# A change to a kernel

A Trainium2 kernel in raw Bass. Each change is traced through the code before it is run; then its result is given, and at the end why.

## The inputs

From the reference program:

~~~python
kernel_name = 'mk_lm_tower_d1_tok_ids1024_r4_3bb9a3'
~~~

The reference program's inputs, by name, type and shape:

~~~text
x: int32 [8, 256]
L0_tok_emb: float32 [7500, 256]
L0_tok_attn_w: float32 [4, 4, 256, 256]
L0_tok_attn_b: float32 [4, 4, 256]
L0_tok_ln_a: float32 [4, 2, 256]
L0_tok_ln_b: float32 [4, 2, 256]
L0_tok_w1: float32 [4, 256, 1024]
L0_tok_b1: float32 [4, 1024]
L0_tok_w2: float32 [4, 1024, 256]
L0_tok_b2: float32 [4, 256]
L0_tok_norm_a: float32 [256]
L0_tok_norm_b: float32 [256]
L0_attn_gamma: float32 [256]
L0_attn_w_qkv: float32 [256, 3072]
L0_attn_w_out: float32 [1024, 256]
L0_attn_pm_k: float32 [16, 16, 64]
L0_attn_pm_v: float32 [16, 16, 64]
L0_ffn_gate_w: float32 [256, 16]
L0_ffn_gate_b: float32 [16]
L0_ffn_ew1: float32 [16, 256, 512]
L0_ffn_ew3: float32 [16, 256, 512]
L0_ffn_ew2: float32 [16, 512, 256]
L0_ffn_sw1: float32 [2, 256, 512]
L0_ffn_sw3: float32 [2, 256, 512]
L0_ffn_sw2: float32 [2, 512, 256]
~~~

## The kernel

This version passes the check below. Parts that the changes do not touch are left out, as marked.

~~~python
import concourse.bass as bass
from concourse import mybir
from contextlib import ExitStack
import numpy as np
F32 = mybir.dt.float32
I32 = mybir.dt.int32
U32 = mybir.dt.uint32
ALU = mybir.AluOpType
ACT = mybir.ActivationFunctionType
AX = mybir.AxisListType
P = 128
B, S, D = 8, 256, 256
NT = S // P
KD = D // P
# ... lines 15 to 20 left out
INNER = HEADS2 * DH2
CT = INNER // P
KEYS2 = PM + P
LN_EPS, RMS_EPS = 1e-5, 1e-6
E, TOPK, HID, SHARED = 16, 2, 512, 2
N = B * S
CAP = -(-(N * TOPK * 5) // (E * 4))
HT = HID // P
# ... lines 29 to 33 left out
    def __init__(self, sem, per, credit=0):
        self.sem, self.per, self.credit = sem, per, credit
# ... lines 36 to 38 left out
    def up(self, ins, by=1):
        ins.then_inc(self.sem, by)
        self.n += by
    def wait(self, eng, n=None, t=None):
# ... lines 43 to 46 left out
class SecondNorm:
# ... lines 48 to 65 left out
    def step(self, nc, dve, chain, held, h, normab, s, n):
# ... lines 67 to 90 left out
        if n == 2:
            chain.wait(dve)
            chain.up(nc.vector.tensor_tensor(h[:, s], h[:, s], normab[:, 0:1, :].to_broadcast((P, NT, D)), ALU.mult))
            chain.wait(dve)
            chain.up(nc.vector.tensor_tensor(h[:, s], h[:, s], normab[:, 1:2, :].to_broadcast((P, NT, D)), ALU.add))
# ... lines 96 to 107 left out
def embed_and_encoder(nc, io, h, ident, weights, wqkv, wout, norm, normab, gamma, pmk, w_yT, w_qT0, w_kT0):
# ... lines 109 to 111 left out
    with ctx:
        sb = lambda name, shape, dt=F32: ctx.enter_context(nc.sbuf_tensor(name, shape, dt))
        pb = lambda name, shape: ctx.enter_context(nc.psum_tensor(name, shape, F32))
        sem = lambda name: ctx.enter_context(nc.semaphore(name))
        cols = [sb(f"cols{i}", [P, COLS]) for i in range(2)]
        rows = [sb(f"rows{i}", [P, 3, D]) for i in range(2)]
        wqkvo = [w[:, 0:2048].rearrange("p (t k n) -> p t k n", t=4, k=KD) for w in weights]
        w1 = [w[:, 2048:4096].rearrange("p (k n) -> p k n", k=KD) for w in weights]
        w2 = [w[:, 4096:6144].rearrange("p (k n) -> p k n", k=FT) for w in weights]
# ... lines 121 to 148 left out
        scratch = sb("scratch", [P, 9])
        bank = [pb(f"bank{i}", [P, 512]) for i in range(8)]
        order = []
# ... lines 152 to 156 left out
        def use(u, b):
            if u[0] == "w" or 0 <= u[0] < JOBS:
                order.append((u, b))
# ... lines 160 to 180 left out
        place = {u: (b, sum(x == b for _, x in order[:n])) for n, (u, b) in enumerate(order)}
# ... lines 182 to 190 left out
        s_free = [sem(f"s_free{i}") for i in range(8)]
# ... lines 192 to 195 left out
        def acquire(pe, u):
            b, n = place[u]
            pe.wait_ge(s_free[b], n + 1)
            return bank[b]
        def filled(ins, u):
            ins.then_inc(s_full[place[u][0]], 1)
        def take(eng, u):
            b, n = place[u]
            eng.wait_ge(s_full[b], n + 1)
            return bank[b]
        def release(ins, u):
            ins.then_inc(s_free[place[u][0]], 1)
        def evacuated(eng, u):
            b, n = place[u]
            eng.wait_ge(s_free[b], n + 2)
        real = lambda j: 0 <= j < JOBS
        buf = lambda j: (j // B) % 2
        block = ctx.enter_context(nc.Block(no_gpsimd_drain=True))
        @block.sync
        def _(sp):
            sp.dma_start(idx[:], io["idx"]).then_inc(s_idx, 16)
            sp.dma_start(pe_sb[:], io["pe"]).then_inc(s_const, 16)
            sp.dma_start(ident[:], io["ident"]).then_inc(s_const, 16)
            sp.dma_start(cols[0][:], io["cols"][0]).then_inc(s_w[0], 16)
            sp.wait_ge(s_gather[0], 16 * NT)
            sp.dma_start(weights[0][:, 0:1024], io["wtok"][0, :, 0:1024]).then_inc(s_w[0], 16)
            sp.dma_start(qmask[:], io["qmask"]).then_inc(s_w[0], 16)
            sp.dma_start(weights[0][:, 1024:2048], io["wtok"][0, :, 1024:2048]).then_inc(s_rest, 16)
            sp.dma_start(rows[0][:], io["rows"][0].partition_broadcast(P)).then_inc(s_rest, 16)
            evacuated(sp, (0, "k"))
            sp.dma_start(weights[0][:, 2048:], io["wtok"][0, :, 2048:]).then_inc(s_wf[0], 16)
            for l in range(1, L):
                evacuated(sp, ((l - 1) * B - 1 if l >= 2 else 0, "down", 1))
                sp.dma_start(weights[l % 2][:, 0:2048], io["wtok"][l, :, 0:2048]).then_inc(s_w[l % 2], 16)
                sp.dma_start(cols[l % 2][:], io["cols"][l]).then_inc(s_w[l % 2], 16)
                sp.dma_start(rows[l % 2][:], io["rows"][l].partition_broadcast(P)).then_inc(s_w[l % 2], 16)
                sp.dma_start(weights[l % 2][:, 2048:], io["wtok"][l, :, 2048:]).then_inc(s_wf[l % 2], 16)
            sp.dma_start(normab[:], io["normab"].partition_broadcast(P)).then_inc(s_w2c, 16)
            sp.dma_start(gamma[:], io["gamma"]).then_inc(s_w2c, 16)
            sp.dma_start(pmk[:], io["pmk"]).then_inc(s_w2c, 16)
            sp.dma_start(wqkv[:], io["wqkv"]).then_inc(s_w2, 16)
            sp.dma_start(wout[:], io["wout"]).then_inc(s_w2, 16)
        @block.gpsimd
        def _(pool):
# ... lines 240 to 258 left out
            for j in range(JOBS + 1):
# ... lines 260 to 264 left out
                if j == JOBS - 4:
                    norm.root(nc, pool, expo, 0, 0)
                if j == JOBS - 2:
                    norm.root(nc, pool, expo, 1, 1)
                if real(j - 1):
                    root(2, j - 1)
                if j == JOBS - 4:
                    norm.root(nc, pool, expo, 0, 1)
                if j == JOBS - 3:
                    norm.root(nc, pool, expo, 1, 0)
        @block.tensor
        def _(pe):
            pe.wait_ge(s_const, 32)
            def transposed(u, src, ready, n):
                g = acquire(pe, u)
                pe.wait_ge(ready, n)
                for k in range(KD):
                    for i in range(NT):
                        last = pe.transpose(g[:, k * S + i * P:k * S + i * P + P],
                                            src[:, i, k * P:(k + 1) * P], ident[:])
# ... lines 285 to 294 left out
            def feature_major(j, name, n):
                if not real(j):
                    return
                if name == "q":
                    evacuated(pe, (j, "yT"))
# ... lines 300 to 319 left out
            def project_out(j):
                if real(j):
                    evacuated(pe, (j, "o"))
                    token_major(j, "wo", oT, 3)
            def scores(j, c):
                if not real(j):
                    return
                if c == 0:
                    evacuated(pe, (j, "q"))
                    evacuated(pe, (j, "k"))
# ... lines 330 to 338 left out
            def turn_probs(j, c, n):
# ... lines 340 to 342 left out
                evacuated(pe, (j, "S", 4 * c + n))
                p = probs[(4 * c + n) % 8]
                for x in range(2):
                    for kb in range(NT):
                        last = pe.transpose(g[:, (NT * x + kb) * P:(NT * x + kb + 1) * P], p[:, x, kb * P:(kb + 1) * P], ident[:])
                filled(last, (j, "pt", 4 * c + n))
            def pv(j, c):
                if not real(j):
                    return
                if c == 0:
                    acquire(pe, (j, "o"))
                    evacuated(pe, (j, "v"))
                for n in (2, 3):
                    evacuated(pe, (j, "pt", 4 * c + n))
                qt, ch = c // 2, c % 2
                for x in range(2):
                    for kb in range(NT):
                        for n in range(4):
                            out = bank[6][32 * n:32 * n + 32, ch * S + qt * P:ch * S + (qt + 1) * P]
# ... lines 362 to 365 left out
            def ffn_up(j, i):
                if not real(j):
                    return
                if i == 0:
                    evacuated(pe, (j, "y2T"))
# ... lines 371 to 379 left out
            def ffn_down(j, i):
                if not real(j):
                    return
                if i == 0:
                    for n in (0, 2, 3):
                        evacuated(pe, (j, "up", n))
# ... lines 386 to 390 left out
            def second(u):
                _, n, i = u
                g = acquire(pe, u)
                if n == "yT":
                    pe.wait_ge(norm.s_yn, 1)
                    for k in range(KD):
                        for i in range(NT):
                            last = pe.transpose(g[:, k * S + i * P:k * S + i * P + P], norm.yn[:, i, k * P:(k + 1) * P], ident[:])
                    return filled(last, u)
                if n == "q" and i == 0:
                    pe.wait_ge(s_w2, 32)
                    evacuated(pe, ("w", "yT", 0))
                for x in range(2):
                    m = "qk".index(n) * CT + 2 * i + x
                    for k in range(KD):
                        last = pe.matmul(g[:, x * S:(x + 1) * S], wqkv[:, k, m * P:(m + 1) * P],
                                         w_yT[:, k, :], start=(k == 0), stop=(k == KD - 1))
                filled(last, u)
            def idle(n, x=0):
                z = v[x][:].rearrange("p i n x d -> p (i n x d)")
                for _ in range(n):
                    pe.matmul(bank[6][:], z[:, 0:P], z[:, 512:1024], start=True, stop=True)
# ... lines 413 to 470 left out
        @block.scalar
        def _(act):
# ... lines 473 to 483 left out
            def exps(j, c, n):
# ... lines 485 to 488 left out
                g = bank[place[j, "S", u][0]]
# ... lines 490 to 494 left out
            def copy_pt(j, c, n):
# ... lines 496 to 499 left out
                release(nc.scalar.activation(pts[(4 * c + n) % 8][:], g[:].rearrange("p (x k s) -> p x k s", x=2, k=NT), ACT.Copy), u)
            def r_out(j):
# ... lines 502 to 504 left out
                release(nc.scalar.activation(rT[:], g[:], ACT.Copy), (j, "rT"))
# ... lines 506 to 522 left out
            def second_out(u):
# ... lines 524 to 527 left out
                if n == "yT":
                    act.wait_ge(s_w2c, 48)
                    for k in range(KD):
                        last = nc.scalar.activation(w_yT[:, k, :], g[:, k * S:(k + 1) * S], ACT.Copy, scale=gamma[:, k:k + 1])
                else:
                    last = nc.scalar.activation(w_qT0[:, 2 * i:2 * i + 2, :], g[:].rearrange("p (x s) -> p x s", x=2),
                                                ACT.Copy, scale=float(DH2 ** -0.5))
# ... lines 535 to 568 left out
        @block.vector
        def _(dve):
            for i in range(8):
                nc.vector.memset(scratch[:, i:i + 1], 0.0).then_inc(s_free[i], 1)
# ... lines 573 to 586 left out
            def after_held():
                step.wait(dve)
                step.up(nc.vector.memset(scratch[:, 8:], 0.0))
# ... lines 590 to 655 left out
            def recips(j):
                if not real(j):
                    return
                evacuated(dve, (j, "S", 15))
# ... lines 660 to 663 left out
            def o_norm(j):
                if not real(j):
                    return
                evacuated(dve, (j, "rT"))
# ... lines 668 to 676 left out
            def attended(j):
# ... lines 678 to 682 left out
                evacuated(dve, (j, "wo"))
            def fed_forward(j, i):
# ... lines 685 to 689 left out
                evacuated(dve, u)
# ... lines 691 to 699 left out
            def second_norm(s, n):
                if n == 2:
                    dve.wait_ge(s_w2c, 48)
                norm.step(nc, dve, step, scratch[:, 8:], h, normab, s, n)
            def second_q_out(u):
                i = u[2]
                g = take(dve, u)
                release(nc.vector.tensor_scalar(w_qT0[:, 2 * i:2 * i + 2, :], g[:].rearrange("p (x s) -> p x s", x=2),
                                                float(DH2 ** -0.5), None, ALU.mult), u)
            def second_k_out(i):
                u = ("w", "k", i)
                g = take(dve, u)
                release(nc.vector.tensor_copy(w_kT0[:, 2 * i:2 * i + 2, :, PM:],
# ... lines 713 to 719 left out
            for j in range(JOBS + 2):
                for c in range(GROUPS):
# ... lines 722 to 763 left out
                    if (j, c) == (JOBS - 1, 0):
                        for w in range(NT):
                            nc.vector.tensor_copy(w_kT0[:, :, w, 0:PM], pmk[:, :, 0, :])
# ... lines 767 to 772 left out
def attention_and_shared(nc, io, h, ident, weights, wqkv, wout, norm, normab, gamma, pmk, w_yT, w_qT0, w_kT0,
                         loads, XS, half_of, sem, block):
    T16 = B * NT
    GR = 4 * B
    UP = SHARED * HT
# ... lines 778 to 786 left out
    with ctx:
# ... lines 788 to 791 left out
        yT = w_yT
        qT = [w_qT0, sb("w_qT1", [P, CT, S])]
        kT = [w_kT0, sb("w_kT1", [P, CT, NT, KEYS2])]
# ... lines 795 to 802 left out
        scratch = sb("w_scratch", [P, 9])
# ... lines 804 to 828 left out
        before = sb("before", [P, P])
# ... lines 830 to 844 left out
        shared = weights[1][:].rearrange("p (s n) -> p s n", s=SHARED)
        w1 = [shared[:, e, 0:KD * HID].rearrange("p (k n) -> p k n", k=KD) for e in range(SHARED)]
        w3 = [shared[:, e, KD * HID:2 * KD * HID].rearrange("p (k n) -> p k n", k=KD) for e in range(SHARED)]
        w2 = [shared[:, e, 2 * KD * HID:].rearrange("p (k n) -> p k n", k=HT) for e in range(SHARED)]
        silu = [sb(f"silu{i}", [P, S]) for i in range(4)]
        gT = [weights[0][:, 2048 * a:2048 * (a + 1)].rearrange("p (k s) -> p k s", k=UP) for a in range(2)]
        bank = [ctx.enter_context(nc.psum_tensor(f"w_bank{i}", [P, 512], F32)) for i in range(8)]
# ... lines 852 to 857 left out
        order = []
        def use(u, b):
            order.append((u, b))
# ... lines 861 to 905 left out
        ring = 0
        for q in range(EARLY, PAIRS * SLOTS):
            t, n = divmod(q, SLOTS)
            if n < 2 * UP:
                use(("up", t) + divmod(n, UP), ring % 7)
                ring += 1
            elif (n - 2 * UP) % 4 == 0:
                use(("down", t, (n - 2 * UP) // 4), ring % 7)
                ring += 1
            if q == LAST_X:
                use(("xT", B - 1), ring % 7)
                ring += 1
            if q == LAST_LG:
                use(("lg", B - 1), ring % 7)
                ring += 1
            if q == KEYS_AT:
                use(("search",), 7)
        place = {u: (b, sum(x == b for _, x in order[:n])) for n, (u, b) in enumerate(order)}
        assert len(place) == len(order)
        s_full = [sem(f"w_full{i}") for i in range(8)]
        s_free = [sem(f"w_free{i}") for i in range(8)]
# ... lines 927 to 931 left out
        def acquire(pe, u):
            b, n = place[u]
            pe.wait_ge(s_free[b], n + 1)
            return bank[b]
        def filled(ins, u):
            ins.then_inc(s_full[place[u][0]], 1)
        def take(eng, u):
            b, n = place[u]
            eng.wait_ge(s_full[b], n + 1)
            return bank[b]
        def release(ins, u):
            ins.then_inc(s_free[place[u][0]], 1)
        def evacuated(eng, u):
            b, n = place[u]
            eng.wait_ge(s_free[b], n + 2)
        @block.sync
        def _(sp):
# ... lines 949 to 954 left out
            sp.dma_start(half_of[:], io["half_of"]).then_inc(s_gconst, 16)
            sp.dma_start(weights[1][:], io["shared"].rearrange("p s n -> p (s n)")).then_inc(s_shared, 16)
            sp.wait_ge(s_zero, 2)
            for r in range(0, E * CAP, 4 * P):
# ... lines 959 to 961 left out
            evacuated(sp, ("v", B - 1, 3))
            for e in range(2):
                loads.up(sp, e)
                loads.down(sp, e)
            sp.wait_ge(loads.s_scat, 16 * TOPK * T16)
            for e in range(2):
                loads.places(sp, e)
        @block.gpsimd
        def _(pool):
# ... lines 971 to 975 left out
            for a in range(2):
                pool.wait_ge(s_expo, 2 + a)
                nc.gpsimd.memset(loads.rows[a][64:P, CAP // P, 0:D], 0.0).then_inc(s_expo, 1)
# ... lines 979 to 982 left out
            for s in range(B + 1):
                if seq(s + 2):
                    norm.root(nc, pool, expo, s + 2, 0)
                if seq(s - 1) and s < B:
                    gate_root(s - 1)
                if seq(s + 2):
                    norm.root(nc, pool, expo, s + 2, 1)
            gate_root(B - 1)
            pool.wait_ge(s_zero, 2 + 16 * (E * CAP // (4 * P)))
            begin = {8: ("down", PAIRS - 2, 1)}
            begin.update({14 + 6 * i: ("up", PAIRS - 1) + divmod(4 + 5 * i, UP) for i in range(3)})
            for k in range(TOPK):
                pool.wait_ge(s_slots, k + 1)
                for j in range(T16):
                    if T16 * k + j in begin:
                        evacuated(pool, begin[T16 * k + j])
                    pool.indirect_dma_start(XS, bass.IndirectOffsetOnAxis(ap=slot_u[k][:, j:j + 1], axis=0), x_all[:, j, :], None,
                                            bounds_check=E * CAP - 1, oob_is_err=False).then_inc(loads.s_scat, 16)
        @block.tensor
        def _(pe):
# ... lines 1003 to 1016 left out
            def turn_probs(G, part):
# ... lines 1018 to 1022 left out
                if part < 2:
                    for n in range(4):
                        last = pe.transpose(g[:, n * P:(n + 1) * P], p[:, PM:, 4 * part + n], ident[:])
                else:
                    last = pe.transpose(g[:, 0:P], p[:, 0:PM, :].rearrange("p e n -> p (e n)"), ident[:])
                filled(last, u)
            def pv(G):
# ... lines 1030 to 1032 left out
                if half == 0:
                    evacuated(pe, ("v", G // 4, 2 * w))
                    evacuated(pe, ("v", G // 4, 2 * w + 1))
                o = acquire(pe, ("o", G))
                for part in (1, 2):
                    evacuated(pe, ("pt", G, part))
# ... lines 1039 to 1045 left out
            def y_T(s):
                u = ("yT", s)
                g = acquire(pe, u)
                pe.wait_ge(norm.s_yn, s + 1)
                for k in range(KD):
                    for i in range(NT):
                        last = pe.transpose(g[:, k * S + i * P:k * S + i * P + P], norm.yn[:, i, k * P:(k + 1) * P], ident[:])
                filled(last, u)
            def project(n, s, i):
                u = (n, s, i)
                if n == "q" and i == 0:
                    evacuated(pe, ("yT", s))
                g = acquire(pe, u)
                if n in "qk":
                    for x in range(2):
                        m = "qk".index(n) * CT + 2 * i + x
                        for k in range(KD):
                            last = pe.matmul(g[:, x * S:(x + 1) * S], wqkv[:, k, m * P:(m + 1) * P],
                                             yT[:, k, :], start=(k == 0), stop=(k == KD - 1))
                else:
                    w, half = divmod(i, 2)
                    for k in range(KD):
                        last = pe.matmul(g[:], yT[:, k, w * P:(w + 1) * P],
                                         wqkv[:, k, 2 * INNER + half * 512:2 * INNER + (half + 1) * 512],
                                         start=(k == 0), stop=(k == KD - 1))
                filled(last, u)
            def project_out(s, i):
                u = ("wo", s, i)
                g = acquire(pe, u)
                for half in range(2):
                    evacuated(pe, ("o", 4 * s + 2 * i + half))
                for k in range(CT):
                    last = pe.matmul(g[:, 0:D], oT[:, k, i * P:(i + 1) * P], wout[:, k, :], start=(k == 0), stop=(k == CT - 1))
                filled(last, u)
            def x_T(s):
# ... lines 1081 to 1083 left out
                for k in range(KD):
                    for i in range(NT):
                        last = pe.transpose(g[:, k * S + i * P:k * S + i * P + P], x_all[:, s * NT + i, k * P:(k + 1) * P], ident[:])
                filled(last, u)
            def logits(s):
# ... lines 1089 to 1092 left out
                evacuated(pe, ("xT", s))
# ... lines 1094 to 1099 left out
            def up(u):
                _, t, a, i = u
                e, m = divmod(i, HT)
# ... lines 1103 to 1109 left out
            def down(t, a, i, part):
                u = ("down", t, a)
                if i == 0 and part == 0:
                    acquire(pe, u)
                    evacuated(pe, ("up", t, a, UP - 1))
                g = bank[place[u][0]]
                for k in range(HALF * part, HALF * (part + 1)):
                    e, m = divmod(k, HT)
                    last = pe.matmul(g[:, i * D:(i + 1) * D], gT[a][:, k, i * P:(i + 1) * P], w2[e][:, m, :],
# ... lines 1119 to 1172 left out
            def selection(q):
                if q == KEYS_AT:
# ... lines 1175 to 1177 left out
                    for x in range(2):
                        last = pe.transpose(sps[:, x * P:(x + 1) * P], kv[:, x, :], ident[:])
# ... lines 1180 to 1192 left out
                if n == 7:
                    pe.wait_ge(s_tail, 4)
                    for x in range(2):
                        last = pe.transpose(sps[:, x * P:(x + 1) * P], slots[:, x, :], ident[:])
                    last.then_inc(s_off, 1)
            sps = bank[7]
# ... lines 1199 to 1210 left out
        @block.scalar
        def _(act):
            def exps(G, j):
# ... lines 1214 to 1216 left out
                g = bank[place["S", G, j][0]]
# ... lines 1218 to 1222 left out
            def copy_pt(G, part):
# ... lines 1224 to 1228 left out
                release(nc.scalar.activation(pts[:, to:to + n, :], g[:, 0:n * P].rearrange("p (n s) -> p n s", n=n), ACT.Copy), u)
            def o_out(G):
# ... lines 1231 to 1234 left out
                release(nc.scalar.activation(oT[:, 4 * half:4 * half + 4, w * P:(w + 1) * P],
                                             g[:].rearrange("p (m s) -> p m s", m=4), ACT.Copy), ("o", G))
            def q_out(s, i):
                if seq(s):
                    u = ("q", s, i)
                    g = take(act, u)
                    release(nc.scalar.activation(qT[s % 2][:, 2 * i:2 * i + 2, :], g[:].rearrange("p (x s) -> p x s", x=2),
                                                 ACT.Copy, scale=float(DH2 ** -0.5)), u)
            def v_out(s, i):
                if seq(s):
# ... lines 1245 to 1247 left out
                    release(nc.scalar.activation(v[:, w, half * 512:(half + 1) * 512], g[:], ACT.Copy), u)
            def y_out(s):
                if seq(s):
                    u = ("yT", s)
                    g = take(act, u)
                    for k in range(KD):
                        last = nc.scalar.activation(yT[:, k, :], g[:, k * S:(k + 1) * S], ACT.Copy, scale=gamma[:, k:k + 1])
                    release(last, u)
            def x_out(s):
                if seq(s):
                    u = ("xT", s)
                    if s == 0:
                        act.wait_ge(s_zero, 2 + 16 * (E * CAP // (4 * P)))
                    g = take(act, u)
                    release(nc.scalar.activation(xT[:, :, s * S:(s + 1) * S], g[:].rearrange("p (k s) -> p k s", k=KD), ACT.Copy), u)
            def logits_out(s):
                if seq(s):
                    u = ("lg", s)
                    g = take(act, u)
                    release(nc.scalar.activation(logit[:, NT * s:NT * s + NT, :], g[:, 0:NT * E].rearrange("p (t e) -> p t e", e=E),
                                                 ACT.Copy), u)
# ... lines 1269 to 1274 left out
            def silus(u):
# ... lines 1276 to 1278 left out
                if n >= 4:
                    evacuated(act, upper(n - 4))
# ... lines 1281 to 1284 left out
            def stored(t):
                for a in range(2):
                    s = 2 * t + a
                    evacuated(act, ("down", t, a))
                    act.dma_start(io["out"].rearrange("(s i p) d -> s p i d", p=P, i=NT)[s], h[:, s]).then_inc(loads.s_base, 16)
# ... lines 1290 to 1343 left out
        @block.vector
        def _(dve):
            for i in range(8):
                nc.vector.memset(scratch[:, i:i + 1], 0.0).then_inc(s_free[i], 1)
            step = Tally(s_step, 0)
            held = scratch[:, 8:9]
            step.up(nc.vector.memset(ones[:], 1.0))
            step.up(nc.vector.memset(found[:], -1))
            for w in range(NT):
                last = nc.vector.tensor_copy(kT[1][:, :, w, 0:PM], pmk[:, :, 0, :])
# ... lines 1354 to 1373 left out
            def norm_probs(G):
# ... lines 1375 to 1377 left out
                evacuated(dve, ("S", G, 3))
# ... lines 1379 to 1381 left out
            def normalise(s, n):
                if seq(s):
                    norm.step(nc, dve, step, held, h, normab, s, n)
# ... lines 1385 to 1395 left out
            def gate_stats(s):
                if seq(s):
                    evacuated(dve, ("wo", s, 1))
# ... lines 1399 to 1415 left out
            def choose(s, part):
# ... lines 1417 to 1419 left out
                if part == 0:
                    evacuated(dve, ("lg", s))
# ... lines 1422 to 1446 left out
            def up_out(u):
# ... lines 1448 to 1450 left out
                g = bank[place[u][0]]
                release(nc.vector.tensor_tensor(gT[a][:, i, :], g[:, S:2 * S], silu[n % 4][:], ALU.mult), u)
# ... lines 1453 to 1500 left out
            sps = bank[7]
            def search(q):
# ... lines 1503 to 1508 left out
                if SEARCH_AT <= q < RANK_AT:
                    at = q - SEARCH_AT
                    dve.wait_ge(s_tot, at + 1)
                    do(nc.vector.tensor_scalar(passed[:], sps[:, 0:1], float(CAP) - 0.5, -1.0, ALU.is_gt, ALU.mult))
# ... lines 1513 to 1526 left out
            def rank(q):
# ... lines 1528 to 1530 left out
                    do(nc.vector.tensor_scalar(eq, keysT, found[:].bitcast(F32), None, ALU.is_equal))
                    do(nc.vector.tensor_scalar(asg, keysT, NEG, None, ALU.is_gt))
                if n == 1:
                    dve.wait_ge(s_off, 1)
                    do(nc.vector.tensor_scalar(need[:], sps[:, 0:1], -1.0, float(CAP), ALU.mult, ALU.add))
                    ranked(eq)
                if n == 3:
                    offsets(2)
                    for x in range(2):
                        last = nc.vector.tensor_scalar(run[:, x, :], run[:, x, :], off[:, x:x + 1], need[:, 0:1], ALU.add, ALU.is_le)
                    do(last)
                    do(nc.vector.tensor_tensor(eq, eq, run, ALU.mult))
                    do(nc.vector.tensor_tensor(keep, gt, eq, ALU.add))
                    do(nc.vector.tensor_tensor(keep, keep, asg, ALU.mult))
                    ranked(keep)
                if n == 6:
                    offsets(3)
                    for x in range(2):
                        last = nc.vector.tensor_scalar(run[:, x, :], run[:, x, :], off[:, x:x + 1], base[:, 0:1], ALU.add, ALU.add)
                    do(last)
                    do(nc.vector.tensor_tensor(run, run, keep, ALU.mult))
                    nc.vector.tensor_scalar(slots, run, float(E * CAP), None, ALU.add).then_inc(s_tail, 1)
                if n == 8:
                    dve.wait_ge(s_off, 4)
                    do(nc.vector.tensor_copy(slotm[:], sps[:, 0:2 * P].rearrange("p (t e) -> p t e", e=E)))
                    for k in range(TOPK):
                        do(nc.vector.tensor_tensor(work[:], slotm[:], pick[k][:], ALU.mult))
                        do(nc.vector.tensor_reduce(slotf[:], work[:], AX.X, ALU.add))
                        nc.vector.tensor_copy(slot_u[k][:], slotf[:]).then_inc(s_slots, 1)
                        dve.wait_ge(s_slots, k + 1)
            def down_out(t, a):
                u = ("down", t, a)
                g = take(dve, u)
                release(nc.vector.scalar_tensor_tensor(out=h[:, 2 * t + a], in0=g[:].rearrange("p (i d) -> p i d", i=NT),
                                                       scalar=1.0 / SHARED, in1=h[:, 2 * t + a], op0=ALU.mult, op1=ALU.add), u)
            gate_stats(B - 1)
            for q in range(EARLY, PAIRS * SLOTS):
                t, n = divmod(q, SLOTS)
                search(q)
                rank(q)
                if n < 2 * UP:
                    up_out(("up", t) + divmod(n, UP))
                elif n % 4 == 3:
                    down_out(t, (n - 2 * UP) // 4)
                if q == EARLY:
                    gate_norm(B - 1)
                if q == LAST_LG:
                    choose(B - 1, 0)
# ... lines 1579 to 1585 stand in the diff
        self.rows = [sb(f"xrows{a}", [P, -(-CAP // P), ROW]) for a in range(2)]
        self.s_up = [sem(f"e_up{a}") for a in range(2)]
        self.s_down = [sem(f"e_down{a}") for a in range(2)]
        self.s_rows = [sem(f"e_rows{a}") for a in range(2)]
        self.s_scat, self.s_base = sem("e_scat"), sem("e_base")
    def up(self, sp, e):
        sp.dma_start(self.we[e % 2][:, 0:4 * HID], self.io["experts"][e, :, 0:4 * HID]).then_inc(self.s_up[e % 2], 16)
    def down(self, sp, e):
        sp.dma_start(self.we[e % 2][:, 4 * HID:], self.io["experts"][e, :, 4 * HID:]).then_inc(self.s_down[e % 2], 16)
    def places(self, sp, e):
        full = CAP // P
        a, src = e % 2, self.XS[e * CAP:(e + 1) * CAP, :]
# ... lines 1598 to 1604 stand in the diff
    REST = CAP - FULL * P
    assert REST == 64
    with ctx:
        sb = lambda name, shape, dt=F32: ctx.enter_context(nc.sbuf_tensor(name, shape, dt))
        we, rows, s_rows = loads.we, loads.rows, loads.s_rows
        w1 = [w[:, 0:KD * HID].rearrange("p (k n) -> p k n", k=KD) for w in we]
        w3 = [w[:, KD * HID:2 * KD * HID].rearrange("p (k n) -> p k n", k=KD) for w in we]
        w2 = [w[:, 2 * KD * HID:].rearrange("p (k n) -> p k n", k=HT) for w in we]
        xeT = [sb(f"xeT{a}", [P, KD, CAP]) for a in range(2)]
        silu = [sb(f"e_silu{i}", [P, CAP]) for i in range(4)]
        gT = [sb(f"e_gT{a}", [P, HT, CAP]) for a in range(2)]
        tokf = sb("e_tokf", [P, RT])
        tok = [sb(f"e_tok{a}", [P, RT], U32) for a in range(3)]
        wcol = [sb(f"e_wcol{a}", [P, RT]) for a in range(3)]
        sums = sb("e_sums", [P, FULL, D])
        rest = sb("e_rest", [P, D // 2])
        scratch = sb("e_scratch", [P, 6])
        bank = [ctx.enter_context(nc.psum_tensor(f"e_bank{i}", [P, 512], F32)) for i in range(8)]
        order = [(0, "xT", k) for k in range(KD)]
        for e in range(E):
            order += [(e, "up", i) for i in range(HT)]
# ... lines 1626 to 1632 stand in the diff
        s_down, s_rest = sem("e_down_full"), sem("e_rest_full")
        s_old = [sem(f"e_old{i}") for i in range(RT)]
        tokens = io["out"]
        halves = io["out"].rearrange("n (x d) -> (n x) d", x=2)
        def acquire(pe, u):
            b, n = place[u]
            pe.wait_ge(s_free[b], n + 1)
            return bank[b]
        def filled(ins, u):
            ins.then_inc(s_full[place[u][0]], 1)
        def take(eng, u):
            b, n = place[u]
            eng.wait_ge(s_full[b], n + 1)
            return bank[b]
        def release(ins, u):
            ins.then_inc(s_free[place[u][0]], 1)
        def evacuated(eng, u):
            b, n = place[u]
            eng.wait_ge(s_free[b], n + 2)
        @block.sync
        def _(sp):
            def places(e):
                if e < E:
                    for k in range(KD):
                        take(sp, (e - 2, "xT", k))
                    sp.wait_ge(s_tok, e - 1)
                    loads.places(sp, e)
            places(2)
            for e in range(E - 1):
                if e and e + 1 < E:
                    sp.wait_ge(s_rest, e)
                    loads.down(sp, e + 1)
                places(e + 3)
                if e + 2 < E:
                    take(sp, (e, "up", 2 * HT - 1))
                    loads.up(sp, e + 2)
        @block.gpsimd
        def _(pool):
            pool.wait_ge(loads.s_base, 16 * B)
            for e in range(E):
                at = lambda i: bass.IndirectOffsetOnAxis(ap=tok[e % 3][:, i:i + 1], axis=0)
                part = lambda i: sums[:, i, :] if i < FULL else rest[:]
                table = lambda i: tokens if i < FULL else halves
                last = lambda i: N - 1 if i < FULL else 2 * N - 1
                pool.wait_ge(s_tok, e + 1)
                if e:
                    pool.wait_ge(s_done, 16 * RT * e)
                for i in range(RT):
                    pool.indirect_dma_start(part(i), None, table(i), at(i),
                                            bounds_check=last(i), oob_is_err=False).then_inc(s_old[i], 16)
                for i in range(RT):
                    pool.wait_ge(s_new, RT * e + i + 1)
                    pool.indirect_dma_start(table(i), at(i), part(i), None,
                                            bounds_check=last(i), oob_is_err=False).then_inc(s_done, 16)
            pool.wait_ge(s_done, 16 * RT * E)
        @block.tensor
        def _(pe):
            def rows_T(e):
                a = e % 2
                pe.wait_ge(s_rows[a], 48 * (e // 2 + 1))
                for k in range(KD):
                    u = (e, "xT", k)
                    g = acquire(pe, u)
                    for i in range(RT):
                        last = pe.transpose(g[:, i * P:(i + 1) * P], rows[a][:, i, k * P:(k + 1) * P], ident[:])
                    filled(last, u)
            def up(e, i):
                a, u = e % 2, (e, "up", i)
                m, x = divmod(i, 2)
                if i == 0:
                    pe.wait_ge(loads.s_up[a], 16 * (e // 2 + 1))
                    for k in range(KD):
                        evacuated(pe, (e, "xT", k))
                g = acquire(pe, u)
                for k in range(KD):
                    last = pe.matmul(g[:, 0:CAP], (w1, w3)[x][a][:, k, m * P:(m + 1) * P], xeT[a][:, k, :],
                                     start=(k == 0), stop=(k == KD - 1))
                filled(last, u)
# ... lines 1711 to 1730 stand in the diff
            for e in range(E):
                for i in range(HT):
                    up(e, i)
                if e:
                    down(e - 1)
                if e + 1 < E:
                    rows_T(e + 1)
                for i in range(HT, 2 * HT):
                    up(e, i)
            down(E - 1)
        @block.scalar
        def _(act):
            def rows_out(e):
                u = (e, "xT", 0)
                g = take(act, u)
                release(nc.scalar.activation(xeT[e % 2][:, 0, :], g[:, 0:CAP], ACT.Copy), u)
            def silus(e, m):
                n, u = e * HT + m, (e, "up", 2 * m)
                g = take(act, u)
# ... lines 1750 to 1756 stand in the diff
                        rows_out(e + 1)
# ... lines 1758 to 1767 stand in the diff
            def rows_out(e):
                a, u = e % 2, (e, "xT", 1)
                g = take(dve, u)
                release(nc.vector.tensor_copy(xeT[a][:, 1, :], g[:, 0:CAP]), u)
                if e:
                    dve.wait_ge(s_tok, e)
                nc.vector.tensor_copy(wcol[e % 3][:], rows[a][:, :, D + 1 + e])
                nc.vector.tensor_copy(tokf[:, 0:FULL], rows[a][:, 0:FULL, D])
                step.up(nc.vector.tensor_scalar(tokf[:, FULL:RT], rows[a][:, FULL:RT, D], 2.0, half_of[:, 0:1], ALU.mult, ALU.add))
                step.wait(dve)
                nc.vector.tensor_copy(tok[e % 3][:], tokf[:]).then_inc(s_tok, 1)
            def up_out(e, m):
                u = (e, "up", 2 * m + 1)
                evacuated(dve, (e, "up", 2 * m))
                g = take(dve, u)
# ... lines 1783 to 1796 stand in the diff
                for m in range(HT):
                    if m == HT // 2:
                        if e:
                            add(e - 1)
                        if e + 1 < E:
                            rows_out(e + 1)
                    up_out(e, m)
            add(E - 1)
def build(nc, io):
    XS = nc.dram_tensor("expert_rows", [E * CAP, ROW], F32).ap()
    with ExitStack() as ctx:
        sb = lambda name, shape, dt=F32: ctx.enter_context(nc.sbuf_tensor(name, shape, dt))
        sem = lambda name: ctx.enter_context(nc.semaphore(name))
        h = sb("h", [P, B, NT, D])
        ident = sb("ident", [P, P])
        half_of = sb("half_of", [P, 1])
        normab = sb("normab", [P, 2, D])
        gamma = sb("gamma", [P, KD])
        pmk = sb("pmk", [P, CT, 1, PM])
        norm = SecondNorm(sb, sem)
        w_yT = sb("w_yT", [P, KD, S])
        weights = [sb(f"weights{i}", [P, 6144]) for i in range(2)]
        w_qT0 = weights[0][:, 0:2048].rearrange("p (c s) -> p c s", c=CT)
        w_kT0 = weights[0][:, 2048:4352].rearrange("p (c w s) -> p c w s", c=CT, w=NT)
        wqkv = sb("wqkv", [P, KD, 3 * INNER])
        wout = sb("wout", [P, CT, D])
# ... lines 1823 to 1831 stand in the diff
    t = {}
    t["idx"] = g["x"].reshape(B, NT, P).transpose(2, 0, 1).reshape(P, B * NT)
    t["emb"] = g["L0_tok_emb"]
    aw, w1, w2 = cut(g["L0_tok_attn_w"]), cut(g["L0_tok_w1"]), cut(g["L0_tok_w2"])
    t["wtok"] = np.concatenate([aw.transpose(0, 2, 1, 3, 4).reshape(L, P, -1),
                                w1.reshape(L, P, -1), w2.reshape(L, P, -1)], axis=2)
    col = lambda w: w.reshape(L, -1, P).transpose(0, 2, 1)
    ab = g["L0_tok_attn_b"]
    t["cols"] = np.concatenate([col(g["L0_tok_ln_a"]), col(g["L0_tok_ln_b"]), col(ab[:, 0]), col(ab[:, 1]),
                                col(g["L0_tok_b1"])], axis=2)
    t["rows"] = np.stack([ab[:, 2], ab[:, 3], g["L0_tok_b2"]], axis=1)
    pos = np.arange(S, dtype=np.float32)[:, None]
    div = np.exp(np.arange(0, D, 2, dtype=np.float32) * -(np.log(10000.0) / D))
    pe = np.zeros((S, D), np.float32)
    pe[:, 0::2], pe[:, 1::2] = np.sin(pos * div), np.cos(pos * div)
    t["pe"] = pe.reshape(NT, P, D).transpose(1, 0, 2)
    t["ident"] = np.eye(P, dtype=np.float32)
    t["qmask"] = ((np.arange(P) // DK)[:, None] % STRIP == np.arange(STRIP)).astype(np.float32) * np.float32(DK ** -0.5)
    t["wqkv"], t["wout"] = cut(g["L0_attn_w_qkv"]), cut(g["L0_attn_w_out"])
    t["gamma"] = g["L0_attn_gamma"].reshape(KD, P).T
    t["normab"] = np.stack([g["L0_tok_norm_a"], g["L0_tok_norm_b"]])
    t["pmk"] = g["L0_attn_pm_k"].reshape(CT, 2, PM, DH2).transpose(1, 3, 0, 2).reshape(P, CT, 1, PM)
    pmv = np.zeros((PM, 8, HEADS2, DH2), np.float32)
    for n in range(HEADS2):
        pmv[:, n % 8, n, :] = g["L0_attn_pm_v"][n]
    t["pmv"] = pmv.reshape(P, INNER)
    ex = lambda p: [cut(g[f"L0_ffn_{p}w{i}"]) for i in (1, 3, 2)]
    t["experts"] = np.concatenate([w.reshape(E, P, -1) for w in ex("e")], axis=2)
    t["shared"] = np.concatenate([w.reshape(SHARED, P, -1) for w in ex("s")], axis=2).transpose(1, 0, 2)
    t["gate_w"], t["gate_b"] = cut(g["L0_ffn_gate_w"]), g["L0_ffn_gate_b"].reshape(1, E)
    t["iota"] = np.arange(E, dtype=np.float32).reshape(1, E)
    t["tokid"] = np.arange(N, dtype=np.float32).reshape(B * NT, P, 1).transpose(1, 0, 2)
    t["half_of"] = (np.arange(P) >= P // 2).astype(np.float32).reshape(P, 1)
    e, t8 = np.arange(P) % E, np.arange(P) // E
    same = e[:, None] == e[None, :]
    t["same"] = same.astype(np.float32)
    t["before"] = (same & (t8[:, None] < t8[None, :])).astype(np.float32)
    t["bits"] = np.broadcast_to(np.array([-1] + [1 << (31 - i) for i in range(1, 32)] + [0], np.int32), (P, 33))
    t["base"] = (e * CAP - 1 - E * CAP).astype(np.float32).reshape(P, 1)
    kj = np.arange(KEYS2)[None, :] - PM
    t["mask"] = np.where((kj < 0) | (np.arange(P)[:, None] >= kj), 0.0, NEG).astype(np.float32).reshape(P, 1, KEYS2)
    return {k: np.ascontiguousarray(a) for k, a in t.items()}
OUT = ((B * S, D), "float32")
def declare(nc, arrays):
    io = {k: nc.dram_tensor(f"in_{k}", a.shape, mybir.dt.from_np(a.dtype), kind="ExternalInput").ap()
          for k, a in arrays.items()}
    io["out"] = nc.dram_tensor("out_0", OUT[0], F32, kind="ExternalOutput").ap()
    return io
# ... lines 1880 to 1887 left out
~~~

## The check

Each version is built for the chip and then run in the instruction-level simulator with its race detector on. The run must end, and the outputs must be finite and agree with the reference within bounds. A version can fail by a data race, a semaphore race, a deadlock, NaN or inf, wrong values, a read of memory that it has not written, or a refusal by the build. The simulator fills memory that was never written with NaN and refuses most reads of bytes that still belong to an earlier tile.

## Change 1, to the kernel above

~~~diff
--- before.py
+++ after.py
@@ -1579,7 +1579,7 @@
                     choose(B - 1, 1)
         def bank_left(eng, b):
             eng.wait_ge(s_free[b], sum(x == b for _, x in order) + 1)
-        return bank_left
+        return bank_left, (ring - 1) % 7
 class ExpertLoads:
     def __init__(self, io, XS, we, sb, sem):
         self.io, self.XS, self.we = io, XS, we
@@ -1598,7 +1598,7 @@
         sp.dma_start(self.rows[a][:, 0:full, :], src[0:full * P, :].rearrange("(i p) d -> p i d", p=P)).then_inc(self.s_rows[a], 16)
         sp.dma_start(self.rows[a][0:CAP - full * P, full, :], src[full * P:, :]).then_inc(self.s_rows[a], 16)
         sp.dma_start(self.rows[a][64:64 + CAP - full * P, full, D:], src[full * P:, D:]).then_inc(self.s_rows[a], 16)
-def experts(nc, io, ident, loads, half_of, sem, block, bank_left):
+def experts(nc, io, ident, loads, half_of, sem, block, bank_left, last_bank):
     ctx = ExitStack()
     RT = -(-CAP // P)
     FULL = CAP // P
@@ -1626,7 +1626,8 @@
             if e + 1 < E:
                 order += [(e + 1, "xT", k) for k in range(KD)]
             order += [(e, "up", i) for i in range(HT, 2 * HT)]
-        place = {u: (n % 6, n // 6) for n, u in enumerate(order)}
+        first_bank = (last_bank + 1) % 7 % 6
+        place = {u: ((first_bank + n) % 6, n // 6) for n, u in enumerate(order)}
         s_full = [sem(f"e_full{i}") for i in range(6)]
         s_free = [sem(f"e_free{i}") for i in range(6)]
         s_step, s_tok, s_new, s_done = sem("e_step"), sem("e_tok_ready"), sem("e_new"), sem("e_done")
@@ -1711,20 +1712,21 @@
             def down(e):
                 a = e % 2
                 pe.wait_ge(loads.s_down[a], 16 * (e // 2 + 1))
-                for i in range(HT):
-                    evacuated(pe, (e, "up", 2 * i + 1))
                 if e:
                     pe.wait_ge(s_new, RT * e)
-                g = bank[6]
+                else:
+                    bank_left(pe, 6)
                 for i in range(FULL):
                     for k in range(HT):
-                        last = pe.matmul(g[:, i * D:(i + 1) * D], gT[a][:, k, i * P:(i + 1) * P],
+                        if i == 0:
+                            evacuated(pe, (e, "up", 2 * k + 1))
+                        last = pe.matmul(bank[6 + i][:, 0:D], gT[a][:, k, i * P:(i + 1) * P],
                                          w2[a][:, k, :], start=(k == 0), stop=(k == HT - 1))
-                last.then_inc(s_down, 1)
-                g = bank[7]
+                    last.then_inc(s_down, 1)
+                pe.wait_ge(s_new, RT * e + 1)
                 for k in range(HT):
                     for x in range(2):
-                        last = pe.matmul(g[64 * x:64 * x + 64, 0:D // 2], gT[a][:, k, FULL * P:CAP],
+                        last = pe.matmul(bank[6][64 * x:64 * x + 64, D:D + D // 2], gT[a][:, k, FULL * P:CAP],
                                          w2[a][:, k, x * (D // 2):(x + 1) * (D // 2)], start=(k == 0), stop=(k == HT - 1))
                 last.then_inc(s_rest, 1)
             rows_T(0)
@@ -1750,7 +1752,14 @@
                 if n >= 4:
                     evacuated(act, ((n - 4) // HT, "up", 2 * ((n - 4) % HT) + 1))
                 release(nc.scalar.activation(silu[n % 4][:], g[:, 0:CAP], ACT.Silu), u)
+            def hand_over(n):
+                i = (first_bank + n) % 6
+                bank_left(act, i)
+                nc.scalar.activation(scratch[:, i:i + 1], half_of[:, 0:1], ACT.Copy).then_inc(s_free[i], 1)
+            for n in range(5):
+                hand_over(n)
             rows_out(0)
+            hand_over(5)
             for e in range(E):
                 for m in range(HT):
                     if m == HT // 2 and e + 1 < E:
@@ -1758,10 +1767,6 @@
                     silus(e, m)
         @block.vector
         def _(dve):
-            bank_left(dve, 6)
-            for i in range(6):
-                bank_left(dve, i)
-                nc.vector.memset(scratch[:, i:i + 1], 0.0).then_inc(s_free[i], 1)
             step = Tally(s_step, 0)
             step.up(nc.vector.memset(sums[:], 0.0))
             step.up(nc.vector.memset(rest[:], 0.0))
@@ -1783,14 +1788,14 @@
                 release(nc.vector.tensor_tensor(gT[e % 2][:, m, :], g[:, 0:CAP], silu[(e * HT + m) % 4][:], ALU.mult), u)
             def add(e):
                 w = wcol[e % 3]
-                dve.wait_ge(s_down, e + 1)
                 for i in range(FULL):
+                    dve.wait_ge(s_down, FULL * e + i + 1)
                     dve.wait_ge(s_old[i], 16 * (e + 1))
-                    nc.vector.scalar_tensor_tensor(out=sums[:, i, :], in0=bank[6][:, i * D:(i + 1) * D], scalar=w[:, i:i + 1],
+                    nc.vector.scalar_tensor_tensor(out=sums[:, i, :], in0=bank[6 + i][:, 0:D], scalar=w[:, i:i + 1],
                                                    in1=sums[:, i, :], op0=ALU.mult, op1=ALU.add).then_inc(s_new, 1)
                 dve.wait_ge(s_rest, e + 1)
                 dve.wait_ge(s_old[FULL], 16 * (e + 1))
-                nc.vector.scalar_tensor_tensor(out=rest[:], in0=bank[7][:, 0:D // 2], scalar=w[:, FULL:RT],
+                nc.vector.scalar_tensor_tensor(out=rest[:], in0=bank[6][:, D:D + D // 2], scalar=w[:, FULL:RT],
                                                in1=rest[:], op0=ALU.mult, op1=ALU.add).then_inc(s_new, 1)
             rows_out(0)
             for e in range(E):
@@ -1823,9 +1828,9 @@
         loads = ExpertLoads(io, XS, [wqkv[:, a, :] for a in range(2)], sb, sem)
         embed_and_encoder(nc, io, h, ident, weights, wqkv, wout, norm, normab, gamma, pmk, w_yT, w_qT0, w_kT0)
         block = ctx.enter_context(nc.Block(no_gpsimd_drain=True))
-        bank_left = attention_and_shared(nc, io, h, ident, weights, wqkv, wout, norm, normab, gamma, pmk, w_yT, w_qT0, w_kT0,
+        bank_left, last_bank = attention_and_shared(nc, io, h, ident, weights, wqkv, wout, norm, normab, gamma, pmk, w_yT, w_qT0, w_kT0,
                                          loads, XS, half_of, sem, block)
-        experts(nc, io, ident, loads, half_of, sem, block, bank_left)
+        experts(nc, io, ident, loads, half_of, sem, block, bank_left, last_bank)
 def layout(x):
     g = {k: np.asarray(a) for k, a in x.items()}
     cut = lambda w: w.reshape(*w.shape[:-2], w.shape[-2] // P, P, w.shape[-1]).swapaxes(-3, -2)
~~~

### Trace

1. The hunks, in order.
 - `attention_and_shared` also returns `(ring - 1) % 7`, the bank of the last ring unit; `experts` takes it as `last_bank`.
 - `place` in `experts` is rotated by `first_bank`, over banks 0-5 with `s_full`/`s_free`.
 - `down` on PE: full tile 0 goes to bank 6 columns 0:256, full tile 1 to bank 7 columns 0:256, and the rest to bank 6 columns 256:384. It touches `s_down`, `s_new`, `s_rest`, and adds `bank_left(pe, 6)`.
 - ScalarE gains `hand_over`, reading `half_of` and writing `scratch`, with increments on `s_free`.
 - VectorE loses `bank_left` for banks 0-6 and the six memsets.
 - `add` waits on `s_down` per tile and reads the new columns.
 - `build` unpacks and passes the pair.

2. Constants. CAP = ceil(2048·2·5/64) = 320, so FULL = 2, REST = 64, RT = 3. HID 512 gives HT = 4, KD = 2. Bank width is 512 fp32, and 256+128 = 384 fits. `bank[6 + i]` for i = 0, 1 gives 6 and 7, both existing.

3. Is the rotation consistent? `first_bank` lies in 0..5 for every `last_bank`: 5 gives 6%6 = 0, 6 gives 0. Units n = 0..5 occupy six distinct banks, and n//6 counts earlier units on the same bank. `hand_over(n)` uses the same `(first_bank + n) % 6`. The counts `n + 1` and `n + 2` start from one handover increment per bank, as the removed memsets gave. Closed by those formulas.

4. Can the split handover hang? ScalarE hands over n = 0..4, then `rows_out(0)` takes unit n = 0. PE's `rows_T(0)` acquires n = 0 and 1, both given. Units n = 2..4 are `up` 0..2; n = 5 is `up` 3, given by `hand_over(5)` right after. Handover waits only on attention-phase releases, and VectorE's attention stream precedes its expert stream, so no expert work is needed for them. `rows_T(0)` needs `s_rows` at 48, from loads on SP behind `s_scat`, which ScalarE's expert part does not feed. No cycle.

5. Semaphore counts on `s_free`: `acquire` of n//6 = 0 waits for 1, the handover alone. The next increment is the release of a unit that PE filled only after that acquire. Later releases, by ScalarE or VectorE, are chained through acquire, fill and take. No wait can be met by two alternative increments.

6. Down, e = 0. PE waits `bank_left(pe, 6)`, so all attention releases of bank 6 are in. For i = 0 it waits at k = 0..3 for `up` 1, 3, 5, 7 before reading `gT[a][:, k]`. The i = 1 and rest passes read the same four slices, already waited. Is bank 7 free, since nothing calls `bank_left` for it? VectorE's printed `sps` reads lie in `search` and `rank`, ahead of `up_out(0, m)` on the same queue; the Trainium skill (PSUM page) states VectorE's queue is strict FIFO, and the printed reads go through `do`, followed by waits on `s_slots`. PE reaches bank 7 only after the four `up_out` releases. Ordered.

7. Bank collisions within e. Tile 0 completes and `s_down` = 2e+1; VectorE reads bank 6 while PE writes bank 7. PE then waits `s_new >= 3e+1`, the increment of the tile 0 addition, before writing bank 6 columns 256:384. VectorE at that time reads bank 7 for tile 1 (`s_down >= 2e+2`). The rest is read after `s_rest >= e+1`. Banks differ at each overlap.

8. Across e. Down(e) for e > 0 waits `s_new >= 3e`, which includes the rest addition of e−1, so both banks are drained. With e = 1: 3, then 4. With e = 15: 45, then 46. Only VectorE increments `s_new`, in order; the pool's `RT * e + i + 1` matches the unchanged three per expert.

9. Accumulation bits. The rest's start clears the bits of bank 6 in the quadrants written. By the PSUM page this clears bits, not data, and tile 0's group is finished and read. The two halves x = 0 and 1 are open together but on partitions 0-63 and 64-127, different quadrants. Tile 0 and tile 1 groups are sequential, in separate banks. Values stand.

10. Does the new mid-down wait deadlock? PE inside down(e) has issued `up(e+1, 0..3)`. VectorE reaches `add(e)` at m = 2 of e+1, after `up_out` m = 0, 1, which need `up` 0..3 only. `add(e)` also waits `s_old[0] >= 16(e+1)`: the pool gather needs `s_tok >= e+1` from `rows_out(e)` and scatters through e−1, fed by `add(e-1)`. All precede. For e = 15, `add(15)` follows the last `up_out` and PE's down(15) follows all ups. No cycle. SP's `loads.down` still waits `s_rest >= e`, after the last w2 read.

11. `half_of` on ScalarE: who orders its load? It arrives under `s_gconst`, and no wait of ScalarE on it is printed. `bank_left(act, i)` needs every release of that bank. The late ring users `up` and `down` are released by VectorE, which reads `half_of` in `rows_out` with no wait of its own, so its `s_gconst` wait must lie in the attention part, probably in gating ahead of those releases. Its exact line is left out. The copy is SBUF to SBUF, fp32, one column, legal.

12. The removed waits: do they protect overlaid SBUF? `with ctx` in attention releases its tensors, so expert tensors may overlay them in the same block. VectorE now clears `sums` and `rest` without first waiting for its final releases. Which bytes lie there? Ahead of `sums` are 1280+1280+2560+21 = 5141 columns; attention begins with the tensors of the left-out lines 788-791, then `w_qT1` 2048 and `w_kT1` 2304. So `sums`, `rest` and `scratch` fall in tensors declared well before `silu`, the only local operand of the last `up_out`. ScalarE's late releases were observed already through `evacuated(dve, ("lg", s))`. The last `down_out` reads `h` and PSUM only. The exact tensor is unseen; the printed sizes show no overlap with a late operand.

13. Does ScalarE write `scratch` or `xeT` too soon? `stored` waits for `down` units before storing, and `hand_over` adds full bank counts. `xeT[0]` lies over the first tensors of attention, whose last uses ended long before. `gT` reuse at e+2 is covered by `add(e)` having waited `s_rest >= e+1` earlier.

14. Weighing. No printed line gives a certain fault. The riskiest new accesses are VectorE's early clear of `sums` and ScalarE's read of `half_of`; the second is closed by `bank_left(act, i)` behind VectorE's releases, subject to one unseen line. The riskiest PSUM access, the rest in bank 6, is closed by `pe.wait_ge(s_new, RT * e + 1)`. The forecast is a pass, with a data race as the remaining risk.

Verdict before the run: it passes the check (chance of passing: 85 in 100).

### Result

The version passed the check.

## Why change 1 passed

A near version failed with a data race:

~~~text
PsumBankConflict: PSUM bank conflict (core 0): DVE READ(e_bank6) and the earlier PE WRITE(e_bank6) both use PSUM bank 6, partitions 0-31, and nothing orders them: the earlier instruction is PE instruction #9121 and engine DVE is only synchronized with PE instructions through #9117.
Prior Instruction I-22789 :  PE Matmult out=[dt.float32@e_bank6_set+256:[[512, 128], [1, 256]]] in=[dt.float32@wqkv_set+2816:[[6144, 128], [1, 256]], dt.float32@e_gT0_set+1088:[[1280, 128], [1, 128]]] start_tensor_calc=False stop_tensor_calc=True tile_size=(128, 128) tile_position=(0, 0)  update:S[e_down_full]++1
[cut]
~~~

From that version to this one (the hunks that bear on the fault; 6 others are left out):

~~~diff
--- before.py
+++ after.py
@@ -1714,16 +1715,17 @@
                 if e:
                     pe.wait_ge(s_new, RT * e)
-                g = bank[6]
+                else:
+                    bank_left(pe, 6)
                 for i in range(FULL):
                     for k in range(HT):
                         if i == 0:
                             evacuated(pe, (e, "up", 2 * k + 1))
-                        last = pe.matmul(g[:, i * D:(i + 1) * D], gT[a][:, k, i * P:(i + 1) * P],
+                        last = pe.matmul(bank[6 + i][:, 0:D], gT[a][:, k, i * P:(i + 1) * P],
                                          w2[a][:, k, :], start=(k == 0), stop=(k == HT - 1))
                     last.then_inc(s_down, 1)
-                g = bank[7]
+                pe.wait_ge(s_new, RT * e + 1)
                 for k in range(HT):
                     for x in range(2):
-                        last = pe.matmul(g[64 * x:64 * x + 64, 0:D // 2], gT[a][:, k, FULL * P:CAP],
+                        last = pe.matmul(bank[6][64 * x:64 * x + 64, D:D + D // 2], gT[a][:, k, FULL * P:CAP],
                                          w2[a][:, k, x * (D // 2):(x + 1) * (D // 2)], start=(k == 0), stop=(k == HT - 1))
                 last.then_inc(s_rest, 1)
@@ -1787,9 +1792,9 @@
                     dve.wait_ge(s_down, FULL * e + i + 1)
                     dve.wait_ge(s_old[i], 16 * (e + 1))
-                    nc.vector.scalar_tensor_tensor(out=sums[:, i, :], in0=bank[6][:, i * D:(i + 1) * D], scalar=w[:, i:i + 1],
+                    nc.vector.scalar_tensor_tensor(out=sums[:, i, :], in0=bank[6 + i][:, 0:D], scalar=w[:, i:i + 1],
                                                    in1=sums[:, i, :], op0=ALU.mult, op1=ALU.add).then_inc(s_new, 1)
                 dve.wait_ge(s_rest, e + 1)
                 dve.wait_ge(s_old[FULL], 16 * (e + 1))
-                nc.vector.scalar_tensor_tensor(out=rest[:], in0=bank[7][:, 0:D // 2], scalar=w[:, FULL:RT],
+                nc.vector.scalar_tensor_tensor(out=rest[:], in0=bank[6][:, D:D + D // 2], scalar=w[:, FULL:RT],
                                                in1=rest[:], op0=ALU.mult, op1=ALU.add).then_inc(s_new, 1)
             rows_out(0)
~~~

The easiest place to break is the split of `s_down`: `add` now reads tile 0 at `FULL * e + 1` while PE goes on with tile 1. This version sends the tiles to `bank[6 + i][:, 0:D]`, so tile 1 fills bank 7 while VectorE reads bank 6. The rest returns to bank 6, columns 256:384, but only after `pe.wait_ge(s_new, RT * e + 1)`, which the tile 0 addition raises. The next expert's tile 0 waits for `s_new` at `RT * e`, so the rest has been read.

The near version had the same split signal but wrote both tiles to bank 6. Its message names the PE write at `e_bank6_set+256` that updates `e_down_full`, the last matmul of tile 1 (`gT` offset 1088 = 3·320 + 128, so k = 3, i = 1). The DVE read was synchronized only through #9117, four instructions before #9121 and so likely tile 0's last matmul; the read is likely tile 0's addition.

The message supplies the failing rule: same bank and partitions, nothing ordering them. Disjoint columns do not help, as the Trainium skill's PSUM page also states. The starting kernel was protected by one `s_down` increment after both tiles and by `g = bank[7]` for the rest. On a chip: not run.

The trace in hindsight. Step 7 decided it: tile 0 is read from bank 6 while PE writes bank 7, and the rest waits for `s_new` at 3e+1. Step 8 closes the crossing to the next expert, with the waits 3 then 4 for e = 1 and 45 then 46 for e = 15. Step 11 rested on an unseen wait for `half_of`, and steps 12 and 13 on guessed SBUF placement over tensors whose declarations are partly left out. The pass shows that the simulator found no race there, without showing which line orders them. The handover order of step 4 ran without deadlock.

To carry over. When one completion signal over two PSUM tiles is split so that a reader starts after the first, check that the producer's next writes go to another bank or quadrant, or wait for that read; other columns of the same bank and quadrant are not enough.
